# MoE tail of the ViT tower: the gated second-layer biases move from before the expert loop to the last expert pair, the accumulator shares the residual's buffer, and layer1/layer2 are reordered at expert ends

A Trainium2 kernel in raw Bass, reviewed for correctness before it was run.

## The reference

~~~python
import numpy as np
import jax
import jax.numpy as jnp
def _softmax(x, axis=-1):
    return jax.nn.softmax(x, axis=axis)
def _gelu(x):
    return jax.nn.gelu(x, approximate=True)
def _silu(x):
    return jax.nn.silu(x)
def _sigmoid(x):
    return jax.nn.sigmoid(x)
def _layernorm(x, axis=-1, eps=1e-05):
    m = jnp.mean(x, axis=axis, keepdims=True)
    v = jnp.var(x, axis=axis, keepdims=True)
    return (x - m) / jnp.sqrt(v + eps)
def _scatter_add(tgt, idx, src, axis=0):
    return tgt.at[idx].add(src)
def _segment_sum(src, seg, n):
    return jax.ops.segment_sum(src, seg, n)
kernel_name = 'mk_vit_tower_d1_tok_img768_r4_afa6cb'
def setup_inputs(seed: int=0):
    np.random.seed(seed)
    _w = jnp.asarray
    def _rec_inputs():
        import jax
        import jax.numpy as jnp
        _rk = jax.random.key(seed)
        x = -0.000348323 + 0.999952 * jax.random.normal(jax.random.fold_in(_rk, 1), (8, 3, 128, 128), jnp.float32)
        return x
    x = _rec_inputs()
    def _L0_tok_setup():
        import jax, jax.numpy as jnp
        import numpy as np
        PATCH = 16
        DIM = 192
        LN_EPS = 1e-05
        def _spt_forward(x, ln_gamma, ln_beta, w, b):
            B, C, H, W = x.shape
            p = PATCH
            x_right = jnp.pad(x, ((0, 0), (0, 0), (0, 0), (1, 0)))[:, :, :, :-1]
            x_left = jnp.pad(x, ((0, 0), (0, 0), (0, 0), (0, 1)))[:, :, :, 1:]
            x_down = jnp.pad(x, ((0, 0), (0, 0), (1, 0), (0, 0)))[:, :, :-1, :]
            x_up = jnp.pad(x, ((0, 0), (0, 0), (0, 1), (0, 0)))[:, :, 1:, :]
            xc = jnp.concatenate((x, x_right, x_left, x_down, x_up), axis=1)
            C5 = 5 * C
            h, wgrid = (H // p, W // p)
            tokens = xc.reshape(B, C5, h, p, wgrid, p)
            tokens = tokens.transpose(0, 2, 4, 3, 5, 1)
            tokens = tokens.reshape(B, h * wgrid, p * p * C5)
            mean = jnp.mean(tokens, axis=-1, keepdims=True)
            var = jnp.var(tokens, axis=-1, keepdims=True)
            normed = (tokens - mean) * jax.lax.rsqrt(var + LN_EPS) * ln_gamma + ln_beta
            return jnp.einsum('bnd,de->bne', normed, w) + b
        key = jax.random.key(seed)
        k1, k2 = jax.random.split(key)
        B, C, H, W = (32, 3, 96, 96)
        patch_dim = PATCH * PATCH * 5 * C
        x = jax.random.normal(k1, (B, C, H, W), dtype=jnp.float32)
        ln_gamma = jnp.ones((patch_dim,), dtype=jnp.float32)
        ln_beta = jnp.zeros((patch_dim,), dtype=jnp.float32)
        w = jax.random.normal(k2, (patch_dim, DIM), dtype=jnp.float32) * patch_dim ** (-0.5)
        b = jnp.zeros((DIM,), dtype=jnp.float32)
        return {'x': x, 'ln_gamma': ln_gamma, 'ln_beta': ln_beta, 'w': w, 'b': b}
    _L0_tok_all = _L0_tok_setup()
    _L0_tok_in = {k: v for k, v in _L0_tok_all.items() if k in ('ln_gamma', 'ln_beta', 'w', 'b')}
    del _L0_tok_all
    def _L0_attn_setup():
        import jax, jax.numpy as jnp
        import numpy as np
        B, S, D = (2, 512, 192)
        H, STRIDE = (12, 8)
        HD = D // H
        def _stride_mask(S, stride, causal):
            i = jnp.arange(S)[:, None]
            j = jnp.arange(S)[None, :]
            strided = j % stride == 0
            if causal:
                strided = strided & (j <= i)
            return strided | (j == i) | (j == i - 1)
        key = jax.random.key(seed)
        k0, k1, k2 = jax.random.split(key, 3)
        x = jax.random.normal(k0, (B, S, D), dtype=jnp.float32)
        qkv_w = jax.random.normal(k1, (3 * D, D), dtype=jnp.float32) * 0.02
        qkv_b = jnp.zeros((3 * D,), dtype=jnp.float32)
        out_w = jax.random.normal(k2, (D, D), dtype=jnp.float32) * 0.02
        out_b = jnp.zeros((D,), dtype=jnp.float32)
        return {'x': x, 'qkv_w': qkv_w, 'qkv_b': qkv_b, 'out_w': out_w, 'out_b': out_b}
    _L0_attn_all = _L0_attn_setup()
    _L0_attn_in = {k: v for k, v in _L0_attn_all.items() if k in ('qkv_w', 'qkv_b', 'out_w', 'out_b')}
    del _L0_attn_all
    def _L0_ffn_setup():
        import jax, jax.numpy as jnp
        import numpy as np
        E, C, F, K = (8, 192, 768, 2)
        key = jax.random.key(seed)
        k0, k1, k2, k3 = jax.random.split(key, 4)
        B, T = (8, 512)
        return {'x': jax.random.normal(k0, (B, T, C), jnp.float32), 'router_w': jax.random.normal(k1, (E, C), jnp.float32) * 0.02, 'w1': jax.random.normal(k2, (E, C, F), jnp.float32) * 0.02, 'b1': jnp.zeros((E, F), jnp.float32), 'w2': jax.random.normal(k3, (E, F, C), jnp.float32) * 0.02, 'b2': jnp.zeros((E, C), jnp.float32)}
    _L0_ffn_all = _L0_ffn_setup()
    _L0_ffn_in = {k: v for k, v in _L0_ffn_all.items() if k in ('router_w', 'w1', 'b1', 'w2', 'b2')}
    del _L0_ffn_all
    return {'x': x, 'L0_tok_ln_gamma': _L0_tok_in['ln_gamma'], 'L0_tok_ln_beta': _L0_tok_in['ln_beta'], 'L0_tok_w': _L0_tok_in['w'], 'L0_tok_b': _L0_tok_in['b'], 'L0_attn_qkv_w': _L0_attn_in['qkv_w'], 'L0_attn_qkv_b': _L0_attn_in['qkv_b'], 'L0_attn_out_w': _L0_attn_in['out_w'], 'L0_attn_out_b': _L0_attn_in['out_b'], 'L0_ffn_router_w': _L0_ffn_in['router_w'], 'L0_ffn_w1': _L0_ffn_in['w1'], 'L0_ffn_b1': _L0_ffn_in['b1'], 'L0_ffn_w2': _L0_ffn_in['w2'], 'L0_ffn_b2': _L0_ffn_in['b2']}
def reference(x, L0_tok_ln_gamma, L0_tok_ln_beta, L0_tok_w, L0_tok_b, L0_attn_qkv_w, L0_attn_qkv_b, L0_attn_out_w, L0_attn_out_b, L0_ffn_router_w, L0_ffn_w1, L0_ffn_b1, L0_ffn_w2, L0_ffn_b2):
    import jax
    import jax.numpy as jnp
    def _L0_tok_ref(x, ln_gamma, ln_beta, w, b):
        import jax, jax.numpy as jnp
        import numpy as np
        PATCH = 16
        DIM = 192
        LN_EPS = 1e-05
        def _spt_forward(x, ln_gamma, ln_beta, w, b):
            B, C, H, W = x.shape
            p = PATCH
            x_right = jnp.pad(x, ((0, 0), (0, 0), (0, 0), (1, 0)))[:, :, :, :-1]
            x_left = jnp.pad(x, ((0, 0), (0, 0), (0, 0), (0, 1)))[:, :, :, 1:]
            x_down = jnp.pad(x, ((0, 0), (0, 0), (1, 0), (0, 0)))[:, :, :-1, :]
            x_up = jnp.pad(x, ((0, 0), (0, 0), (0, 1), (0, 0)))[:, :, 1:, :]
            xc = jnp.concatenate((x, x_right, x_left, x_down, x_up), axis=1)
            C5 = 5 * C
            h, wgrid = (H // p, W // p)
            tokens = xc.reshape(B, C5, h, p, wgrid, p)
            tokens = tokens.transpose(0, 2, 4, 3, 5, 1)
            tokens = tokens.reshape(B, h * wgrid, p * p * C5)
            mean = jnp.mean(tokens, axis=-1, keepdims=True)
            var = jnp.var(tokens, axis=-1, keepdims=True)
            normed = (tokens - mean) * jax.lax.rsqrt(var + LN_EPS) * ln_gamma + ln_beta
            return jnp.einsum('bnd,de->bne', normed, w) + b
        return _spt_forward(x, ln_gamma, ln_beta, w, b)
    def _L0_attn_ref(x, qkv_w, qkv_b, out_w, out_b):
        import jax, jax.numpy as jnp
        import numpy as np
        B, S, D = (2, 512, 192)
        H, STRIDE = (12, 8)
        HD = D // H
        def _stride_mask(S, stride, causal):
            i = jnp.arange(S)[:, None]
            j = jnp.arange(S)[None, :]
            strided = j % stride == 0
            if causal:
                strided = strided & (j <= i)
            return strided | (j == i) | (j == i - 1)
        Bx, Sx, Dx = x.shape
        qkv = x @ qkv_w.T + qkv_b
        qkv = qkv.reshape(Bx, Sx, 3, H, HD)
        q, k, v = jnp.transpose(qkv, (2, 0, 3, 1, 4))
        scale = HD ** (-0.5)
        attn = jnp.einsum('bhid,bhjd->bhij', q, k) * scale
        mask = _stride_mask(Sx, STRIDE, True)
        attn = jnp.where(mask[None, None], attn, -jnp.inf)
        a = jax.nn.softmax(attn, axis=-1)
        a = jnp.nan_to_num(a, nan=0.0)
        out = jnp.einsum('bhij,bhjd->bhid', a, v)
        out = jnp.transpose(out, (0, 2, 1, 3)).reshape(Bx, Sx, Dx)
        return out @ out_w.T + out_b
    def _L0_ffn_ref(x, router_w, w1, b1, w2, b2):
        import jax, jax.numpy as jnp
        import numpy as np
        E, C, F, K = (8, 192, 768, 2)
        B, T, Cc = x.shape
        flat = x.reshape(-1, Cc)
        logits = flat @ router_w.T
        probs = jax.nn.softmax(logits.astype(jnp.float32), axis=-1)
        top_w, top_i = jax.lax.top_k(probs, K)
        top_w = (top_w / top_w.sum(-1, keepdims=True)).astype(x.dtype)
        out = jnp.zeros_like(flat)
        for e in range(E):
            w_e = jnp.sum(top_w * (top_i == e), axis=-1)[:, None]
            h = jax.nn.gelu(flat @ w1[e] + b1[e], approximate=False)
            out = out + w_e * (h @ w2[e] + b2[e])
        return out.reshape(B, T, Cc)
    h = _L0_tok_ref(x, L0_tok_ln_gamma, L0_tok_ln_beta, L0_tok_w, L0_tok_b)
    h = h + _L0_attn_ref(_layernorm(h, axis=-1), L0_attn_qkv_w, L0_attn_qkv_b, L0_attn_out_w, L0_attn_out_b)
    h = h + _L0_ffn_ref(_layernorm(h, axis=-1), L0_ffn_router_w, L0_ffn_w1, L0_ffn_b1, L0_ffn_w2, L0_ffn_b2)
    return h
_drawn_inputs = setup_inputs
def setup_inputs(seed=0):
    import zlib
    import numpy as np
    out = dict(_drawn_inputs(seed))
    spreads = {'L0_tok_ln_gamma': (1.0, 0.2),
     'L0_tok_ln_beta': (0.0, 0.1),
     'L0_tok_b': (0.0, 0.1),
     'L0_attn_qkv_b': (0.0, 0.288),
     'L0_attn_out_b': (0.0, 0.1),
     'L0_ffn_b1': (0.0, 0.39),
     'L0_ffn_b2': (0.0, 0.1)}
    factors = {}
    for name, (base, spread) in spreads.items():
        noise = np.random.default_rng([zlib.crc32(name.encode()), seed]).standard_normal(out[name].shape)
        drawn = base * np.exp(spread * noise) if base else spread * noise
        out[name] = jnp.asarray(drawn.astype(out[name].dtype))
    for name, factor in factors.items():
        out[name] = (out[name] * factor).astype(out[name].dtype)
    return out
~~~

## The kernel before

This version passed the check below.

Parts that the change does not touch are left out, as marked.

~~~python
from contextlib import ExitStack
import concourse.bass as bass
from concourse import mybir
F32 = mybir.dt.float32
F32R = mybir.dt.float32r
U32 = mybir.dt.uint32
ALU = mybir.AluOpType
ACT = mybir.ActivationFunctionType
AX_X = mybir.AxisListType.X
P = 128
PATCH = 16
LN_EPS = 1e-5
HEADS = 12
STRIDE = 8
NEG = -1e30
def vit_tower(nc, x, tok_gamma, tok_beta, tok_w, tok_b, qkv_w, qkv_b, out_w, out_b,
              router_w, w1, b1, w2, b2, out):
    B, C, IMG, _ = x.shape
    D = tok_w.shape[1]
    E, _, F = w1.shape
    GRID = IMG // PATCH
    S = GRID * GRID
    T = B * S
    TT = T // P
    HD = D // HEADS
    NK = S // STRIDE
    SHIFTS = 5
    FEAT = SHIFTS * C * PATCH * PATCH
    QR = PATCH // 2
    REM = D - P
    FC = F // P
    SPAN = 3 * D + D + E
    OUT0, ROUT0 = 3 * D, 4 * D
    WROWS = 96
    HALO = 112
    NX = 8
    LMH = 2 * D + 2
    HIGH0 = D + 2
    STAGE = 2 * F + FC * D
    assert (D, HD, S, T, E, F) == (192, 16, 64, 512, 8, 768)
    with ExitStack() as ctx:
        def sb(name, shape, dt=F32):
            return ctx.enter_context(nc.sbuf_tensor(name, shape, dt))
        def sem(name):
            return ctx.enter_context(nc.semaphore(name))
        ps = ctx.enter_context(nc.psum_tensor("ps", [P, 8, 512], F32))
# ... lines 47 to 49 left out
        from_left = sb("from_left", [P, P])
        ident = band[:, BAND0:BAND0 + P]
        ones_f = sb("ones_f", [P, P])
        ones_r = sb("ones_r", [P, P], F32R)
# ... lines 54 to 83 left out
        sq_halo = halo[:, 2 * T:].rearrange("p (k t) -> p k t", k=2)
        W1H, W1L, W1R, W2S = 0, F, 2 * F, 3 * F
        wsplit = [sb(f"wsplit{i}", [P, 3 * F + FC * 2 * D], F32R) for i in range(2)]
        wlmh = wsplit[1][:, 0:NX * LMH].rearrange("p (k n) -> p k n", k=NX)
        stage0 = sb("stage0", [P, STAGE])
        staged = [stage0[:, :], early[:, 0:STAGE]]
        mcol = sb("mcol", [P, 2, 2])
        u_part = sb("u_part", [P, D])
        u_sum = sb("u_sum", [P, D])
        bias_row = sb("bias_row", [P, D])
        tokb_row = sb("tokb_row", [P, D])
        qkvb_row = sb("qkvb_row", [P, 3 * D])
        outb_row = sb("outb_row", [P, D])
        st4 = sb("st4", [P, 6, TT])
        h_raw = sb("h", [P, TT * D])
        h = h_raw[:, :].rearrange("p (t d) -> p t d", t=TT)
        PICK0, PICKW = HALO - QR, 2 * HALO - QR
        pick_left, pick_right, pick_last = (h_raw[:, n * PICKW:(n + 1) * PICKW] for n in range(3))
        t_a = sb("t_a", [P, TT, D])
        raw = sb("raw", [P, 9 * 2 * P])
        wraw = raw[0:WROWS, :].rearrange("p (n d) -> p n d", n=9)
        hb, acc = (raw[:, n * TT * D:(n + 1) * TT * D].rearrange("p (t d) -> p t d", t=TT) for n in range(2))
        wat = sb("wat", [P, 3, SPAN], F32R)
        b1raw = sb("b1raw", [E * FC, P])
        b1t = sb("b1t", [P, E * FC])
        b2sb = sb("b2sb", [E, D])
        bqk = sb("bqk", [P, 4])
        bn = sb("bn", [P, 2, TT, 6])
        mv = sb("mv", [P, 2, TT, 2])
        ve = sb("ve", [P, 2, TT])
        rs = sb("rs", [P, 2, TT])
        norm = sb("norm", [P, TT * 2 * P])
        n1 = n2 = norm[:, :].rearrange("p (t n) -> p t n", t=TT)
        tiles = [a.rearrange("p (w q x) -> p w q x", w=GRID, q=QR)
                 for a in (stage0[:, 0:TT * 2 * P], stage0[:, TT * 2 * P:2 * TT * 2 * P], norm[:, :])]
        NT0 = 2
        nt = sb("nt", [P, 4, NT0 + T], F32R)
        kv = shifted[:, 0:TT * 4 * D].rearrange("p (t s n) -> p t s n", t=TT, s=2)
        vbd = shifted[:, TT * 4 * D:TT * 4 * D + B * D].rearrange("p (b n) -> p b n", b=B)
        qtok = shifted[:, TT * 4 * D + B * D:TT * 4 * D + B * D + TT * D].rearrange("p (t n) -> p t n", t=TT)
        kb = halo[:, 0:4 * D].rearrange("p (r s n) -> p r s n", r=2, s=2)
        prod = halo[:, 4 * D:8 * D].rearrange("p (r s n) -> p r s n", r=2, s=2)
        qb = halo[:, 8 * D:10 * D].rearrange("p (r n) -> p r n", r=2)
        qt = sq[:, 0, :, :]
        kts = sq[:, 1, 0, 0:2 * S].rearrange("p (k n) -> p k n", k=2)
        kbd_a = sq[:, 1, 1, :].rearrange("p (b g j) -> p b g j", b=B, g=8)
        kbd_b = sq[:, 2, 0, 0:B * 4 * NK].rearrange("p (b g j) -> p b g j", b=B, g=4)
        NS = NK + 2
        sc = sb("sc", [P, TT, NS, HEADS])
        pr = sb("pr", [P, TT, NS, HEADS])
        mx = sb("mx", [P, TT, HEADS])
        den = sb("den", [P, TT, HEADS])
        rden = sb("rden", [P, TT, HEADS])
        ptsb = sb("ptsb", [WROWS, 2, P])
        ao = merge[:, 0:TT * 2 * P].rearrange("p (t n) -> p t n", t=TT)
        aot = big_r[:, 0:4 * T].rearrange("p (k t) -> p k t", k=4)
        h2 = merge[:, TT * 2 * P:TT * (2 * P + D)].rearrange("p (t n) -> p t n", t=TT)
        n2t = big_r[:, 4 * T:8 * T].rearrange("p (k t) -> p k t", k=4)
        g_hi = big_r[:, 8 * T:12 * T].rearrange("p (k t) -> p k t", k=4)
        g_lo = big_r[:, 12 * T:16 * T].rearrange("p (k t) -> p k t", k=4)
        NG = 4
        gf = early[:, STAGE:STAGE + NG * T].rearrange("p (k t) -> p k t", k=NG)
        lg = sb("lg", [P, TT, E])
        ex = sb("ex", [P, TT, E])
        top = sb("top", [P, TT, 8])
        topi = sb("topi", [P, TT, 8], U32)
        topf = sb("topf", [P, TT, 8])
        oh = sb("oh", [P, 2, TT, E])
        gs = sb("gs", [P, 2, TT])
        gates = sb("gates", [P, TT, E])
        gt = halo[0:E, 0:T].rearrange("e (t p) -> e t p", t=TT)
        lgt = halo[0:E, T:2 * T]
        d_img, d_gb, d_halo_w = sem("d_img"), sem("d_gb"), sem("d_halo_w")
        d_wsh = [[sem(f"d_wsh{half}_{s}") for s in range(SHIFTS)] for half in range(2)]
        d_bqk, c_edge, c_pick, s_wdup = sem("d_bqk"), sem("c_edge"), sem("c_pick"), sem("s_wdup")
        d_rows, d_small = sem("d_rows"), sem("d_small")
        d_stage = [sem("d_stage0"), sem("d_stage1")]
        d_out = sem("d_out")
        c_halo0, c_gath0, c_pool, c_band, c_shiftm, c_ones, c_mask = (
# ... lines 163 to 171 left out
        s_t1, s_t2, s_h = sem("s_t1"), sem("s_t2"), sem("s_h")
        s_bn, s_mv, s_ve, s_rs, s_n = (sem(n) for n in ("s_bn", "s_mv", "s_ve", "s_rs", "s_n"))
        s_hb, s_tile, s_vs, s_vssb = sem("s_hb"), sem("s_tile"), sem("s_vs"), sem("s_vssb")
        s_nt, s_nhi, s_nlo = sem("s_nt"), sem("s_nhi"), sem("s_nlo")
        s_qt, s_qtsb, s_kbd = sem("s_qt"), sem("s_qtsb"), sem("s_kbd")
        s_vps, s_vbd = sem("s_vps"), sem("s_vbd")
        s_tok, s_kvsb = sem("s_tok"), sem("s_kvsb")
        s_kb, s_prod, s_near, s_sps, s_sc, s_mx, s_sub, s_exp = (
            sem(n) for n in ("s_kb", "s_prod", "s_near", "s_sps", "s_sc", "s_mx", "s_sub", "s_exp"))
        s_rden, s_ptps, s_pt, s_pv, s_pvn, s_o = (
            sem(n) for n in ("s_rden", "s_ptps", "s_pt", "s_pv", "s_pvn", "s_o"))
        s_ao = sem("s_ao")
        s_at, s_ahi, s_alo, s_op, s_h2 = (sem(n) for n in ("s_at", "s_ahi", "s_alo", "s_op", "s_h2"))
        s_n2t, s_n2hi, s_n2lo = sem("s_n2t"), sem("s_n2hi"), sem("s_n2lo")
        s_rt, s_gmax, s_gsub, s_gexp, s_gtop, s_gidx, s_goh, s_gden, s_gate = (
            sem(n) for n in ("s_rt", "s_gmax", "s_gsub", "s_gexp", "s_gtop", "s_gidx", "s_goh", "s_gden", "s_gate"))
        s_gtps, s_gt, s_b2, s_acc0 = sem("s_gtps"), sem("s_gt"), sem("s_b2"), sem("s_acc0")
        s_mm1, s_gelu, s_ghi, s_glo, s_mm2 = (sem(n) for n in ("s_mm1", "s_gelu", "s_ghi", "s_glo", "s_mm2"))
        s_w1hi, s_w2hi, s_w1lo, s_w2lo = (sem(n) for n in ("s_w1hi", "s_w2hi", "s_w1lo", "s_w2lo"))
        s_acc = sem("s_acc")
        s_rl, s_rlsb = sem("s_rl"), sem("s_rlsb")
        s_evl, s_w1m, s_dve = sem("s_evl"), sem("s_w1m"), sem("s_dve")
        block = ctx.enter_context(nc.Block())
        XB = [1, 2, 3, 4, 5, 6]
        HB = [1, 2, 3, 4]
        WB = [5, 6, 5, 6]
        EMB0, SQB, UB, BETAB = 1, 7, 0, 7
        SQ0 = 256
        GBH0 = 96
        LAG = 3
        HPB = [0, 1, 2, 3]
        AB = [4, 5, 6, 7]
        WGROUPS = [(0, 0, 4, 0), (1, 0, 4, 0), (0, 4, 4, 384), (1, 4, 4, 384)]
        XGROUPS = 2 * C
        def gather_halo(eng, k):
            px = img.rearrange("p c q (w x) -> p w c q x", x=PATCH)
            g = nc.vector
            q_edge = QR - 1 if k == 0 else 0
            g.tensor_copy(halo_g[:, k, 1:GRID, 0:3 * QR].rearrange("p w (c q) -> p w c q", c=C),
                          px[:, 0:GRID - 1, :, :, PATCH - 1]).then_inc(s_gather, 1)
            g.tensor_copy(halo_g[:, k, 0:GRID - 1, 3 * QR:6 * QR].rearrange("p w (c q) -> p w c q", c=C),
                          px[:, 1:GRID, :, :, 0]).then_inc(s_gather, 1)
            g.tensor_copy(halo_g[:, k, :, 64:HALO].rearrange("p w (c x) -> p w c x", c=C),
                          px[:, :, :, q_edge, :]).then_inc(s_gather, 1)
        GATHERS = 3
        def retile(copy_op, c):
            copy_op(tiles[c], img[:, c].rearrange("p q (w x) -> p w q x", x=PATCH)).then_inc(s_tile, 1)
        def split_low(pool, e, slot):
            st, ws = staged[slot], wsplit[slot]
            pool.wait_ge(s_w1hi, e * 2 + 1)
            nc.gpsimd.tensor_tensor(ws[:, W1L:W1L + F], st[:, 0:F], ws[:, W1H:W1H + F].bitcast(F32),
                                    ALU.subtract).then_inc(s_w1m, 1)
            pool.wait_ge(s_w1m, e + 1)
# ... lines 225 to 232 left out
        def copy(o, a):
            return nc.scalar.activation(o, a, ACT.Copy)
        def split_high(slot, part):
            st, ws = staged[slot], wsplit[slot]
            if part < 2:
                to = (W1H, W1R)[part]
# ... lines 239 to 243 left out
        def small_dmas(sp):
# ... lines 245 to 253 left out
            for n, (o, m) in enumerate(((0, P), (P, REM), (D, P), (D + P, REM))):
                sp.dma_start(bqk[0:m, n:n + 1], qkv_b[o:o + m].unsqueeze(1),
                             allow_slow_non_contiguous=True).then_inc(d_bqk, 16)
            sp.dma_start(b2sb[:], b2).then_inc(d_bqk, 16)
        SMALL_DMAS, BQK_DMAS = 4, 5
        def triple(dst, x_of, w_of, x_stationary):
# ... lines 260 to 265 left out
        HALO_W_DMAS = 3 * C
        def load_expert(sp, e, slot):
            st = staged[slot]
            w1e, w2e = w1[bass.ds(e, 1)], w2[bass.ds(e, 1)]
            sp.dma_start(st[:, 0:F], w1e[:, 0:P, :].rearrange("o p f -> (o p) f")).then_inc(d_stage[slot], 16)
            for half in range(2):
                sp.dma_start(st[half * REM:half * REM + REM, F:2 * F],
                             w1e[:, P:D, :].rearrange("o p f -> (o p) f")).then_inc(d_stage[slot], 16)
            sp.dma_start(st[:, 2 * F:].rearrange("p (c n) -> p c n", c=FC),
                         w2e.rearrange("o (c p) n -> (o p) c n", p=P)).then_inc(d_stage[slot], 16)
        STAGE_DMAS = 4
        @block.sync
        def _(sp):
# ... lines 279 to 282 left out
            OFF = [0, 1, -1, PATCH, -PATCH]
            sp.wait_ge(c_edge, 4)
            for half in range(2):
                for s in range(SHIFTS):
                    lo = half * P + OFF[s]
                    first, last = max(0, lo), min(2 * P, lo + P)
                    sp.dma_start(wsh[first - lo:last - lo, s, half],
                                 wv[first:last, s * C * D:(s + 1) * C * D]).then_inc(d_wsh[half][s], 16)
            sp.wait_ge(c_halo0, 1)
            pv = tok_w.rearrange("(k y x s c) e -> y x s c k e", k=2, x=PATCH, s=SHIFTS, c=C)
# ... lines 293 to 304 left out
            with sp.Fori(1, E // 2) as i:
                for slot in range(2):
                    sp.wait_ge(s_w1lo, i * 2 + slot - 1)
                    sp.wait_ge(s_w2lo, i * 2 + slot - 1)
                    load_expert(sp, i * 2 + slot, slot)
            for t in range(TT):
                sp.wait_ge(s_acc, E * TT + t + 1)
                sp.dma_start(out[t * 2:t * 2 + 2].rearrange("b s d -> (b s) d"),
                             acc[:, t]).then_inc(d_out, 16)
            sp.wait_ge(d_out, 16 * TT)
        @block.gpsimd
        def _(pool):
# ... lines 317 to 377 left out
            for c in range(1, C):
                pool.wait_ge(s_xsq, 2 * c + 2)
                for half in range(2):
                    if c > 1:
                        pool.wait_ge(s_sqsum, 2 * (c - 2) + half + 1)
                    nc.gpsimd.tensor_tensor(sq[:, 0, half], sq[:, 0, half], sq[:, c, half],
                                            ALU.add).then_inc(s_sqsum, 1)
            pool.wait_ge(s_hsq, 1)
            nc.gpsimd.tensor_tensor(sq_halo[0:HALO, 0], sq_halo[0:HALO, 0], sq_halo[0:HALO, 1],
                                    ALU.add).then_inc(s_sqsum, 1)
            pool.wait_ge(c_ones, 4)
            pool.wait_ge(s_stat, 1)
# ... lines 390 to 398 left out
            nc.gpsimd.tensor_tensor(hb[:], h[:], outb_row[:, :].unsqueeze(1).broadcast_to([P, TT, D]),
                                    ALU.add).then_inc(s_hb, 1)
            for t in range(TT):
                pool.wait_ge(s_ve, TT + t + 1)
# ... lines 403 to 409 left out
        def _(act):
# ... lines 411 to 499 left out
            act.wait_ge(s_gsub, 1)
            nc.scalar.activation(ex[:], lg[:], ACT.Exp).then_inc(s_gexp, 1)
            def pair(i, last):
                for j in range(2 * FC):
                    k, f, slot = i * (2 * FC) + j, j % FC, j // FC
# ... lines 505 to 511 left out
                    if f == 0:
                        act.wait_ge(d_stage[1 - slot], (i + 1 + slot) * (16 * STAGE_DMAS))
                    if f in (0, 1, 3, 4):
                        split_high(1 - slot, (0, 1, None, 2, 3)[f])
# ... lines 516 to 519 left out
        def _(pe):
# ... lines 521 to 578 left out
            def embed(chunks):
                for ch in chunks:
                    if ch % C == 0:
                        pe.wait_ge(s_wlo, ch // C + 1)
                    K = P if ch < 2 * C else HALO
# ... lines 584 to 617 left out
            for n, (rem, r0, nr, _) in enumerate(WGROUPS):
                if n >= 2:
                    pe.wait_ge(s_watlo, n - 1)
                for r in range(nr):
                    mm = nc.tensor.transpose(ps[:, WB[n], r * WROWS:(r + 1) * WROWS],
                                             wraw[:, r0 + r, rem * P:(rem + 1) * P], ident[0:WROWS, 0:WROWS])
                if r0:
                    mm = nc.tensor.transpose(ps[:, WB[n], 384:384 + E], wraw[0:E, 8, rem * P:(rem + 1) * P],
                                             ident[0:E, 0:E])
                if n == 3:
                    mm = nc.tensor.transpose(ps[:, WB[n], 400:400 + E * FC], b1raw[:], ident[0:E * FC, 0:E * FC])
                mm.then_inc(s_watps, 1)
            embed(range(C, 2 * C))
# ... lines 631 to 633 left out
            def transposes(src, ready, count, banks, done):
                for r in range(2):
                    for t in range(TT):
                        if r == 0:
                            pe.wait_ge(ready, count(t))
                        mm = nc.tensor.transpose(ps[:, banks[r], t * P:(t + 1) * P], src[:, t, r * P:(r + 1) * P],
                                                 ident)
                    mm.then_inc(done, 1)
            pe.wait_ge(s_watlo, 4)
# ... lines 643 to 657 left out
            triple(ps[:, 3, S:2 * S], nx(strided), wx_(slice(D + P, D + 2 * P)), False).then_inc(s_qt, 1)
            triple(ps[0:S, 4, 0:D], nx(strided), wx_(slice(2 * D, 3 * D)), True).then_inc(s_vs, 1)
            def token_major(t):
                b0 = 3 * (t % 2)
# ... lines 662 to 669 left out
                before = slice(NT0 + t * P - 1, NT0 + (t + 1) * P - 1)
                triple(ps[:, b0, 0:2 * D], nx(own), wx_(slice(D, 3 * D)), True)
                triple(ps[:, b0 + 1, 0:2 * D], nx(before), wx_(slice(D, 3 * D)), True)
                triple(ps[:, b0 + 2, 0:D], nx(own), wx_(slice(0, D)), True).then_inc(s_tok, 1)
            token_major(0)
            token_major(1)
            pe.wait_ge(s_vssb, 1)
            for b in range(B):
                bank, off = 6 + (b // 2) % 2, (b % 2) * D
                if b >= 4 and b % 2 == 0:
                    pe.wait_ge(s_vbd, b // 2 - 1)
                mm = nc.tensor.matmul(ps[0:WROWS, bank, off:off + D], key_rep[:, b].rearrange("p j g -> p (j g)"),
                                      v_s[:], start=True, stop=True)
                if b % 2:
                    mm.then_inc(s_vps, 1)
# ... lines 685 to 688 left out
            for t in range(TT):
                if t >= 1:
                    pe.wait_ge(s_pvn, t)
                for n in range(2):
# ... lines 693 to 695 left out
                    nc.tensor.matmul(ps[rows, 6, 0:64], qt[:, 0, tok],
                                     kbd_a[:, b].rearrange("p g j -> p (g j)"), start=True, stop=True)
                    mm = nc.tensor.matmul(ps[rows, 6, 64:96], qt[0:REM, 1, tok],
                                          kbd_b[0:REM, b].rearrange("p g j -> p (g j)"), start=True, stop=True)
                mm.then_inc(s_sps, 1)
                pe.wait_ge(s_exp, t + 1)
                if t >= 1:
                    pe.wait_ge(s_pt, t)
                nc.tensor.transpose(ps[0:WROWS, 7, 0:P], pr[:, t, 0:NK].rearrange("p j g -> p (j g)"), ident).then_inc(s_ptps, 1)
                pe.wait_ge(s_pt, t + 1)
                for n in range(2):
                    b = 2 * t + n
                    mm = nc.tensor.matmul(ps[n * S:(n + 1) * S, 6, 128:128 + D], ptsb[:, t % 2, n * S:(n + 1) * S],
                                          vbd[0:WROWS, b], start=True, stop=True)
                mm.then_inc(s_pv, 1)
            transposes(ao, s_ao, lambda t: t + 1, (0, 1), s_at)
            pe.wait_ge(s_ahi, 2)
            pe.wait_ge(s_alo, 2)
            for t in range(TT):
                tok = slice(t * P, (t + 1) * P)
                triple(ps[:, 2 + t, 0:D], lambda a: aot[:, a, tok], wx_(slice(OUT0, OUT0 + D)), True)\
                    .then_inc(s_op, 1)
            transposes(n2, s_n, lambda t: 2 * TT + 2 * t + 2, (0, 1), s_n2t)
# ... lines 719 to 721 left out
            def layer1(i, j):
# ... lines 723 to 727 left out
                offs = (W1H, W1L, W1R)
                triple(ps[:, HPB[j % 4], :], lambda a: n2t[:, a, :],
                       lambda b: ws[:, offs[b] + c0:offs[b] + c0 + P], False).then_inc(s_mm1, 1)
            def layer2(i, j):
                f, slot = j % FC, j // FC
                w2c = wsplit[slot][:, W2S + f * 2 * D:W2S + (f + 1) * 2 * D]
                if f == 0:
                    pe.wait_ge(s_w2lo, i * 2 + slot + 1)
                pe.wait_ge(s_glo, i * (2 * FC) + j + 1)
                for t in range(TT):
                    tok = slice(t * P, (t + 1) * P)
                    if f == 0:
                        pe.wait_ge(s_acc, (i * 2 + slot) * TT + t + 1)
                    nc.tensor.matmul(ps[:, AB[t], 0:2 * D], g_hi[:, j % NG, tok], w2c,
                                     start=(f == 0), stop=False)
                    nc.tensor.matmul(ps[:, AB[t], D:2 * D], g_lo[:, j % NG, tok], w2c[:, D:],
                                     start=False, stop=(f == FC - 1)).then_inc(s_mm2, 1)
            layer1(0, 0)
            pe.wait_ge(s_rlsb, 1)
            for t in range(TT):
                mm = nc.tensor.transpose(ps[:, 7, t * E:(t + 1) * E], lgt[:, t * P:(t + 1) * P], ident[0:E, 0:E])
            mm.then_inc(s_rt, 1)
            for j in range(1, LAG):
                layer1(0, j)
            pe.wait_ge(s_gate, 1)
            for t in range(TT):
                mm = nc.tensor.transpose(ps[0:E, AB[0], t * P:(t + 1) * P], gates[:, t], ident)
            mm.then_inc(s_gtps, 1)
            pe.wait_ge(s_gt, 1)
            for t in range(TT):
                nc.tensor.matmul(ps[:, AB[t], 0:D], gt[:, t], b2sb[:], start=True, stop=True).then_inc(s_b2, 1)
            def steps(i, last):
                for j in range(2 * FC):
                    if j + LAG < 2 * FC:
                        layer1(i, j + LAG)
                    elif not last:
                        layer1(i + 1, j + LAG - 2 * FC)
                    layer2(i, j)
            with pe.Fori(0, E // 2 - 1) as i:
                steps(i, False)
            steps(E // 2 - 1, True)
        @block.vector
        def _(dve):
            def tt(o, a, b, op):
                return nc.vector.tensor_tensor(o, a, b, op)
            for edge in (wsh[0:32, 2, 0], wsh[0:32, 4, 0], wsh[96:P, 1, 1], wsh[96:P, 3, 1]):
                nc.vector.memset(edge, 0.0).then_inc(c_edge, 1)
            nc.vector.memset(w_halo[:], 0.0).then_inc(c_halo0, 1)
            dve.wait_ge(s_gbps, 1)
            nc.vector.tensor_copy(gb[:, :, 1:], ps[:, 0, 0:2 * (SHIFTS - 1) * 9]
                                  .rearrange("p (h s k) -> p h s k", h=2, s=SHIFTS - 1)).then_inc(s_gb, 1)
            nc.vector.tensor_copy(gb[:, :, 0].rearrange("p h (k c) -> p h k c", c=C),
                                  gb_nat[:, :, :, 0:C]).then_inc(s_gb, 1)
            dve.wait_ge(s_gb, 2)
            nc.vector.tensor_reduce(mcol[:], gb[:, :, :, 6:8].rearrange("p h s k -> p h k s"), AX_X,
                                    ALU.add).then_inc(s_m, 1)
            dve.wait_ge(s_m, 1)
            nc.vector.tensor_copy(wlmh[:, 0:2 * C, D:D + 2].rearrange("p (h c) k -> p h c k", h=2),
                                  mcol[:, :, :].unsqueeze(2).broadcast_to([P, 2, C, 2])).then_inc(s_m, 1)
# ... lines 787 to 812 left out
            for half in range(2):
                for s in range(SHIFTS):
                    dve.wait_ge(d_wsh[half][s], 16)
                    for c in range(C):
# ... lines 817 to 821 left out
                        else:
                            dve.wait_ge(s_merge, half * C * SHIFTS + (s - 1) * C + c + 1)
                            ins = nc.vector.scalar_tensor_tensor(out=dst, in0=src, scalar=gam, in1=dst,
                                                                 op0=ALU.mult, op1=ALU.add)
                        ins.then_inc(s_merge, 1)
                if half == 1:
# ... lines 828 to 843 left out
            n_chain = [0]
            def link(ins):
                n_chain[0] += 1
                ins.then_inc(s_dve, 1)
                dve.wait_ge(s_dve, n_chain[0])
            dve.wait_ge(c_mask, E)
            link(nc.vector.tensor_reduce(mask[:, 0:NK], tri_p[:], AX_X, ALU.add))
            link(nc.vector.tensor_reduce(mask[:, NK:], near[:], AX_X, ALU.min))
            for n, (rem, _, _, col) in enumerate(WGROUPS):
                width = 384 if col == 0 else SPAN - 384
# ... lines 854 to 859 left out
            dve.wait_ge(d_rows, 16 * 3)
            tt(bias_row[:], ps[:, BETAB, 0:D], tokb_row[:], ALU.add).then_inc(s_urow, 1)
            dve.wait_ge(s_emb, 1)
            dve.wait_ge(s_u, 1)
            tt(u_sum[:], ps[:, UB, HIGH0:LMH], u_part[:], ALU.add).then_inc(s_urow, 1)
            dve.wait_ge(s_emb, 2)
            link(nc.vector.tensor_scalar(st4[:, 0].unsqueeze(2), ps[:, EMB0:EMB0 + TT, D:D + 1], -1.0 / FEAT, None,
                                         ALU.mult))
            link(nc.vector.tensor_scalar(st4[:, 1], ps[:, SQB, SQ0:SQ0 + 2 * TT:2], 1.0 / FEAT, None, ALU.mult))
            link(tt(st4[:, 2], st4[:, 0], st4[:, 0], ALU.mult))
            link(tt(st4[:, 3], st4[:, 1], st4[:, 2], ALU.subtract))
            nc.vector.tensor_scalar(st4[:, 4], st4[:, 3], LN_EPS, None, ALU.add).then_inc(s_stat, 1)
            dve.wait_ge(s_urow, 2)
            for t in range(TT):
                nc.vector.scalar_tensor_tensor(out=t_a[:, t], in0=u_sum[:], scalar=st4[:, 0, t:t + 1],
                                               in1=ps[:, EMB0 + t, HIGH0:LMH], op0=ALU.mult,
                                               op1=ALU.add).then_inc(s_t1, 1)
            for t in range(TT):
                dve.wait_ge(s_t1, t + 1)
                tt(t_a[:, t], t_a[:, t], ps[:, EMB0 + t, 0:D], ALU.add).then_inc(s_t2, 1)
            dve.wait_ge(s_pow, 1)
            for t in range(TT):
                dve.wait_ge(s_t2, t + 1)
                nc.vector.scalar_tensor_tensor(out=h[:, t], in0=t_a[:, t], scalar=st4[:, 5, t:t + 1],
                                               in1=bias_row[:], op0=ALU.mult, op1=ALU.add).then_inc(s_h, 1)
            def layer_norm(which, src, ready, dst):
                base = which * TT
# ... lines 887 to 892 left out
                for t in range(TT):
                    dve.wait_ge(s_mv, base + t + 1)
                    nc.vector.tensor_scalar(ve[:, which, t:t + 1], mv[:, which, t, 1:2], LN_EPS, None,
                                            ALU.add).then_inc(s_ve, 1)
                for t in range(TT):
                    dve.wait_ge(s_rs, base + t + 1)
# ... lines 899 to 913 left out
            def near_scores(t):
                dve.wait_ge(s_kvsb, 3 * t + 3)
                r = t % 2
                tt(kb[:, r], kv[:, t, :, 0:D], qkvb_row[:, D:2 * D].unsqueeze(1).broadcast_to([P, 2, D]),
                   ALU.add).then_inc(s_kb, 1)
                tt(qb[:, r], qtok[:, t], qkvb_row[:, 0:D], ALU.add).then_inc(s_kb, 1)
                dve.wait_ge(s_kb, 2 * t + 2)
                tt(prod[:, r], kb[:, r], qb[:, r].unsqueeze(1).broadcast_to([P, 2, D]),
                   ALU.mult).then_inc(s_prod, 1)
                dve.wait_ge(s_prod, t + 1)
                nc.vector.tensor_reduce(sc[:, t, NK:],
                                        prod[:, r].rearrange("p s (g d) -> p s g d", d=HD), AX_X,
                                        ALU.add).then_inc(s_near, 1)
            def v_blocks(n):
                dve.wait_ge(s_vps, n + 1)
# ... lines 929 to 940 left out
            for t in range(TT):
# ... lines 942 to 944 left out
                tt(sc[:, t, 0:NK], ps[:, 6, 0:HEADS * NK].rearrange("p (g j) -> p j g", j=NK), m3[:, 0:NK],
                   ALU.add).then_inc(s_sc, 1)
                tt(sc[:, t, NK:], sc[:, t, NK:], m3[:, NK:], ALU.add).then_inc(s_sc, 1)
                dve.wait_ge(s_sc, 2 * t + 2)
                nc.vector.tensor_reduce(mx[:, t], sc[:, t].rearrange("p s g -> p g s"), AX_X,
# ... lines 950 to 953 left out
                dve.wait_ge(s_exp, t + 1)
                link(nc.vector.tensor_reduce(den[:, t], pr[:, t].rearrange("p s g -> p g s"), AX_X, ALU.add))
                nc.vector.reciprocal(rden[:, t], den[:, t]).then_inc(s_rden, 1)
                link(tt(prod[:, t % 2].rearrange("p s (g d) -> p s g d", d=HD),
                        kv[:, t, :, D:].rearrange("p s (g d) -> p s g d", d=HD),
                        pr[:, t, NK:].unsqueeze(3).broadcast_to([P, 2, HEADS, HD]),
                        ALU.mult))
                link(tt(prod[:, t % 2, 0], prod[:, t % 2, 0], prod[:, t % 2, 1], ALU.add))
                dve.wait_ge(s_pv, t + 1)
                tt(prod[:, t % 2, 1], prod[:, t % 2, 0], ps[:, 6, 128:128 + D], ALU.add).then_inc(s_pvn, 1)
                dve.wait_ge(s_pvn, t + 1)
                dve.wait_ge(s_rden, t + 1)
                link(tt(prod[:, t % 2, 0].rearrange("p (g d) -> p g d", d=HD),
                        prod[:, t % 2, 1].rearrange("p (g d) -> p g d", d=HD),
                        rden[:, t].unsqueeze(2).broadcast_to([P, HEADS, HD]), ALU.mult))
                tt(ao[:, t, 0:D], prod[:, t % 2, 0], qkvb_row[:, 2 * D:], ALU.add).then_inc(s_o, 1)
            low_parts(s_ahi, (0, 1), aot, s_alo)
            dve.wait_ge(s_hb, 1)
            for t in range(TT):
                dve.wait_ge(s_op, t + 1)
                tt(h2[:, t], hb[:, t], ps[:, 2 + t, 0:D], ALU.add).then_inc(s_h2, 1)
            layer_norm(1, h2, s_h2, n2)
            low_parts(s_n2hi, (0, 1), n2t, s_n2lo)
            dve.wait_ge(s_rt, 1)
            link(nc.vector.tensor_copy(lg[:, :, :], ps[:, 7, 0:TT * E].rearrange("p (t e) -> p t e", t=TT)))
            link(nc.vector.tensor_reduce(gs[:, 0], lg[:], AX_X, ALU.max))
            tt(lg[:], lg[:], gs[:, 0].unsqueeze(2).broadcast_to([P, TT, E]), ALU.subtract).then_inc(s_gsub, 1)
            dve.wait_ge(s_gexp, 1)
            for t in range(TT):
                nc.vector.max(top[:, t], ex[:, t]).then_inc(s_gtop, 1)
            for t in range(TT):
                dve.wait_ge(s_gtop, t + 1)
                nc.vector.max_index(topi[:, t], top[:, t], ex[:, t]).then_inc(s_gidx, 1)
            dve.wait_ge(s_gidx, TT)
            link(nc.vector.tensor_copy(topf[:], topi[:]))
            iota3 = iota_e[:, :].unsqueeze(1).broadcast_to([P, TT, E])
            for n in range(2):
                link(tt(oh[:, n], iota3, topf[:, :, n:n + 1].broadcast_to([P, TT, E]), ALU.is_equal))
                link(tt(oh[:, n], oh[:, n], top[:, :, n:n + 1].broadcast_to([P, TT, E]), ALU.mult))
            link(tt(oh[:, 0], oh[:, 0], oh[:, 1], ALU.add))
            link(tt(gs[:, 0], top[:, :, 0], top[:, :, 1], ALU.add))
            link(nc.vector.reciprocal(gs[:, 1], gs[:, 0]))
            tt(gates[:], oh[:, 0], gs[:, 1].unsqueeze(2).broadcast_to([P, TT, E]), ALU.mult).then_inc(s_gate, 1)
            dve.wait_ge(s_gtps, 1)
            nc.vector.tensor_copy(gt[:], ps[0:E, AB[0], :].rearrange("e (t p) -> e t p", t=TT)).then_inc(s_gt, 1)
            for t in range(TT):
                dve.wait_ge(s_b2, t + 1)
                tt(acc[:, t], h2[:, t], ps[:, AB[t], 0:D], ALU.add).then_inc(s_acc, 1)
            def low_hidden(i, j):
                dve.wait_ge(s_ghi, i * (2 * FC) + j + 1)
                tt(g_lo[:, j % NG], gf[:, j % NG], g_hi[:, j % NG].bitcast(F32), ALU.subtract).then_inc(s_glo, 1)
            def add_expert(e):
                for t0 in range(0, TT, 2):
                    for t in (t0, t0 + 1):
                        dve.wait_ge(s_mm2, e * (FC * TT) + (FC - 1) * TT + t + 1)
                        nc.vector.scalar_tensor_tensor(out=t_a[:, t], in0=ps[:, AB[t], 0:D],
                                                       scalar=gates[:, t, bass.ds(e, 1)], in1=acc[:, t],
                                                       op0=ALU.mult, op1=ALU.add).then_inc(s_evl, 1)
                    for t in (t0, t0 + 1):
                        dve.wait_ge(s_evl, e * TT + t + 1)
                        nc.vector.scalar_tensor_tensor(out=acc[:, t], in0=ps[:, AB[t], D:2 * D],
                                                       scalar=gates[:, t, bass.ds(e, 1)], in1=t_a[:, t],
                                                       op0=ALU.mult, op1=ALU.add).then_inc(s_acc, 1)
            def pair(i, last):
                for slot in range(2):
                    for j in range(LAG, FC + LAG):
                        if j == FC + LAG - 1:
                            add_expert(i * 2 + slot)
                        if not (last and slot == 1 and j >= FC):
                            low_hidden(i, slot * FC + j)
            for j in range(LAG):
                low_hidden(0, j)
            with dve.Fori(0, E // 2 - 1) as i:
                pair(i, False)
            pair(E // 2 - 1, True)
_INS = ["x", "L0_tok_ln_gamma", "L0_tok_ln_beta", "L0_tok_w", "L0_tok_b", "L0_attn_qkv_w", "L0_attn_qkv_b",
        "L0_attn_out_w", "L0_attn_out_b", "L0_ffn_router_w", "L0_ffn_w1", "L0_ffn_b1", "L0_ffn_w2", "L0_ffn_b2"]
def kernel(**inputs):
    import numpy as np
    import concourse.bacc as bacc
    from concourse.bass_utils import run_bass_kernel_spmd
    nc = bacc.Bacc("TRN2", target_bir_lowering=False, num_devices=1)
    arrays, args = {}, []
    for name in _INS:
        a = np.ascontiguousarray(inputs[name])
        arrays[f"in_{name}"] = a
        args.append(nc.dram_tensor(f"in_{name}", a.shape, mybir.dt.from_np(a.dtype), kind="ExternalInput").ap())
    b = inputs["x"].shape[0]
    d = inputs["L0_tok_w"].shape[1]
    s = (inputs["x"].shape[2] // PATCH) ** 2
    out = nc.dram_tensor("out", (b, s, d), F32, kind="ExternalOutput").ap()
# ... lines 1045 to 1048 left out
~~~

## The change

The gate transposes and gated `b2` matmuls no longer sit between the router and the first expert, so the PE can go straight on with expert work. The residual `h2` serves directly as `acc`, and the bias term is added once, just before the last expert is folded in, through hidden-layer banks that are idle by then. The router's copy out of bank 7 now gives `s_acc` its first `TT` counts, so all later waits keep their numbers. At the last chunk of each expert `layer2` goes ahead of the next `layer1`, which lets the accumulation on the Vector engine start earlier.

~~~diff
--- before.py
+++ after.py
@@ -101,9 +101,9 @@
         pick_left, pick_right, pick_last = (h_raw[:, n * PICKW:(n + 1) * PICKW] for n in range(3))
         t_a = sb("t_a", [P, TT, D])
         raw = sb("raw", [P, 9 * 2 * P])
         wraw = raw[0:WROWS, :].rearrange("p (n d) -> p n d", n=9)
-        hb, acc = (raw[:, n * TT * D:(n + 1) * TT * D].rearrange("p (t d) -> p t d", t=TT) for n in range(2))
+        hb = raw[:, 0:TT * D].rearrange("p (t d) -> p t d", t=TT)
         wat = sb("wat", [P, 3, SPAN], F32R)
         b1raw = sb("b1raw", [E * FC, P])
         b1t = sb("b1t", [P, E * FC])
         b2sb = sb("b2sb", [E, D])
@@ -137,8 +137,9 @@
         ptsb = sb("ptsb", [WROWS, 2, P])
         ao = merge[:, 0:TT * 2 * P].rearrange("p (t n) -> p t n", t=TT)
         aot = big_r[:, 0:4 * T].rearrange("p (k t) -> p k t", k=4)
         h2 = merge[:, TT * 2 * P:TT * (2 * P + D)].rearrange("p (t n) -> p t n", t=TT)
+        acc = h2
         n2t = big_r[:, 4 * T:8 * T].rearrange("p (k t) -> p k t", k=4)
         g_hi = big_r[:, 8 * T:12 * T].rearrange("p (k t) -> p k t", k=4)
         g_lo = big_r[:, 12 * T:16 * T].rearrange("p (k t) -> p k t", k=4)
         NG = 4
@@ -189,8 +190,9 @@
         s_mm1, s_gelu, s_ghi, s_glo, s_mm2 = (sem(n) for n in ("s_mm1", "s_gelu", "s_ghi", "s_glo", "s_mm2"))
         s_w1hi, s_w2hi, s_w1lo, s_w2lo = (sem(n) for n in ("s_w1hi", "s_w2hi", "s_w1lo", "s_w2lo"))
         s_acc = sem("s_acc")
         s_rl, s_rlsb = sem("s_rl"), sem("s_rlsb")
+        s_b2add = sem("s_b2add")
         s_evl, s_w1m, s_dve = sem("s_evl"), sem("s_w1m"), sem("s_dve")
         block = ctx.enter_context(nc.Block())
         XB = [1, 2, 3, 4, 5, 6]
         HB = [1, 2, 3, 4]
@@ -199,8 +201,9 @@
         SQ0 = 256
         GBH0 = 96
         LAG = 3
         HPB = [0, 1, 2, 3]
+        GTB = HPB[(2 * FC - LAG - 1) % 4]
         AB = [4, 5, 6, 7]
         WGROUPS = [(0, 0, 4, 0), (1, 0, 4, 0), (0, 4, 4, 384), (1, 4, 4, 384)]
         XGROUPS = 2 * C
         def gather_halo(eng, k):
@@ -748,22 +751,30 @@
                 mm = nc.tensor.transpose(ps[:, 7, t * E:(t + 1) * E], lgt[:, t * P:(t + 1) * P], ident[0:E, 0:E])
             mm.then_inc(s_rt, 1)
             for j in range(1, LAG):
                 layer1(0, j)
-            pe.wait_ge(s_gate, 1)
-            for t in range(TT):
-                mm = nc.tensor.transpose(ps[0:E, AB[0], t * P:(t + 1) * P], gates[:, t], ident)
-            mm.then_inc(s_gtps, 1)
-            pe.wait_ge(s_gt, 1)
-            for t in range(TT):
-                nc.tensor.matmul(ps[:, AB[t], 0:D], gt[:, t], b2sb[:], start=True, stop=True).then_inc(s_b2, 1)
+            def gated_biases():
+                for t in range(TT):
+                    nc.tensor.matmul(ps[:, HPB[t // 2], (t % 2) * D:(t % 2 + 1) * D], gt[:, t], b2sb[:],
+                                     start=True, stop=True).then_inc(s_b2, 1)
             def steps(i, last):
                 for j in range(2 * FC):
+                    if j % FC == FC - 1:
+                        layer2(i, j)
                     if j + LAG < 2 * FC:
                         layer1(i, j + LAG)
                     elif not last:
                         layer1(i + 1, j + LAG - 2 * FC)
-                    layer2(i, j)
+                    if j % FC < FC - 1:
+                        layer2(i, j)
+                    if last and j == 2 * FC - LAG - 1:
+                        pe.wait_ge(s_gate, 1)
+                        for t in range(TT):
+                            mm = nc.tensor.transpose(ps[0:E, HPB[j % 4], t * P:(t + 1) * P], gates[:, t], ident)
+                        mm.then_inc(s_gtps, 1)
+                    if last and j == 2 * FC - LAG:
+                        pe.wait_ge(s_gt, 1)
+                        gated_biases()
             with pe.Fori(0, E // 2 - 1) as i:
                 steps(i, False)
             steps(E // 2 - 1, True)
         @block.vector
@@ -974,9 +985,11 @@
                 tt(h2[:, t], hb[:, t], ps[:, 2 + t, 0:D], ALU.add).then_inc(s_h2, 1)
             layer_norm(1, h2, s_h2, n2)
             low_parts(s_n2hi, (0, 1), n2t, s_n2lo)
             dve.wait_ge(s_rt, 1)
-            link(nc.vector.tensor_copy(lg[:, :, :], ps[:, 7, 0:TT * E].rearrange("p (t e) -> p t e", t=TT)))
+            nc.vector.tensor_copy(lg[:, :, :], ps[:, 7, 0:TT * E].rearrange("p (t e) -> p t e", t=TT))\
+                .then_inc(s_acc, TT)
+            dve.wait_ge(s_acc, TT)
             link(nc.vector.tensor_reduce(gs[:, 0], lg[:], AX_X, ALU.max))
             tt(lg[:], lg[:], gs[:, 0].unsqueeze(2).broadcast_to([P, TT, E]), ALU.subtract).then_inc(s_gsub, 1)
             dve.wait_ge(s_gexp, 1)
             for t in range(TT):
@@ -993,13 +1006,16 @@
             link(tt(oh[:, 0], oh[:, 0], oh[:, 1], ALU.add))
             link(tt(gs[:, 0], top[:, :, 0], top[:, :, 1], ALU.add))
             link(nc.vector.reciprocal(gs[:, 1], gs[:, 0]))
             tt(gates[:], oh[:, 0], gs[:, 1].unsqueeze(2).broadcast_to([P, TT, E]), ALU.mult).then_inc(s_gate, 1)
-            dve.wait_ge(s_gtps, 1)
-            nc.vector.tensor_copy(gt[:], ps[0:E, AB[0], :].rearrange("e (t p) -> e t p", t=TT)).then_inc(s_gt, 1)
-            for t in range(TT):
-                dve.wait_ge(s_b2, t + 1)
-                tt(acc[:, t], h2[:, t], ps[:, AB[t], 0:D], ALU.add).then_inc(s_acc, 1)
+            def add_biases():
+                dve.wait_ge(s_gtps, 1)
+                nc.vector.tensor_copy(gt[:], ps[0:E, GTB, :].rearrange("e (t p) -> e t p", t=TT)).then_inc(s_gt, 1)
+                for t in range(TT):
+                    dve.wait_ge(s_b2, t + 1)
+                    tt(acc[:, t], acc[:, t], ps[:, HPB[t // 2], (t % 2) * D:(t % 2 + 1) * D],
+                       ALU.add).then_inc(s_b2add, 1)
+                dve.wait_ge(s_b2add, TT)
             def low_hidden(i, j):
                 dve.wait_ge(s_ghi, i * (2 * FC) + j + 1)
                 tt(g_lo[:, j % NG], gf[:, j % NG], g_hi[:, j % NG].bitcast(F32), ALU.subtract).then_inc(s_glo, 1)
             def add_expert(e):
@@ -1017,8 +1033,10 @@
             def pair(i, last):
                 for slot in range(2):
                     for j in range(LAG, FC + LAG):
                         if j == FC + LAG - 1:
+                            if last and slot == 1:
+                                add_biases()
                             add_expert(i * 2 + slot)
                         if not (last and slot == 1 and j >= FC):
                             low_hidden(i, slot * FC + j)
             for j in range(LAG):
~~~

## The check

The check is the build for the chip, then a run in the instruction-level simulator with its race detector on. The run must end, and the outputs must be finite and agree with the reference within bounds. The ways it can end:

A. it passes
B. a data race: two accesses to the same memory (SBUF, PSUM or DRAM) that nothing orders, a PSUM bank conflict among them
C. a semaphore race: a wait that different increments can meet, or an increment or clear that is not ordered with a wait and can change what the wait sees
D. deadlock or hang: instructions wait on each other for ever, whether the build finds the cycle, the simulator stops, or the run times out
E. NaN or inf turns up in an output or on the way
F. wrong values: finite, but they differ from the reference by more than the check allows
G. a read of memory that was never written or still holds another tile's data, or an access out of bounds
H. the build refuses the kernel: no space, an operand or instruction that the hardware rules do not allow, or a check of the builder such as low-precision accumulation
I. the chip stops the program with an error

## The review, before the run

Numbers used: TT=4, FC=6, LAG=3, D=192, E=8, HPB=[0,1,2,3], AB=[4,5,6,7], GTB=HPB[8%4]=0.

**PSUM banks of the gated biases (riskiest).** Formerly matmul t wrote `ps[:, AB[t], 0:D]`, one bank per t. Now it writes `ps[:, HPB[t // 2], (t % 2) * D:...]`. So t=0 and t=1 share bank 0, and t=2 and t=3 share bank 1. Each matmul still carries its own `.then_inc(s_b2, 1)`, and `gated_biases` issues all four with no wait between them.

On the Vector engine, `dve.wait_ge(s_b2, t + 1)` lets the t=0 add read bank 0, columns 0:192, as soon as the first matmul completes. The PE is then writing bank 0, columns 192:384, on the same 128 partitions. Nothing orders that read against the t=1 write, and t=2 against t=3 has the same shape in bank 1.

The columns are disjoint, but the Trainium skill's PSUM page says two engines collide per bank and 32-partition quadrant, whatever the address. The overlap is real: the Vector engine has nothing to do but wait on `s_b2`, and the next fp32 matmul follows at once. Visible older code signals once per shared bank, as in `if b % 2: mm.then_inc(s_vps, 1)` or the single increment after the `lg` transposes. The same care is missing here. Waiting for `s_b2 >= 2 * (t // 2) + 2` would close it.

**Same-bank data.** The second `start=True` clears only written-bits, and the t=0 block is not accumulated further, so the values survive.

**Bank 0 for the gate transposes.** They follow `layer2(3, 8)`, which waited on `s_glo` for step 8, hence on the gelu that read bank 0. Safe. The `gt` copy is ordered by `s_gtps` and `s_gt`.

**Bank 1 for the biases.** `layer2(3, 9)` has waited for step 9's low part, so its gelu read is over. Steps 10 and 11 use banks 2 and 3. Safe.

**`s_acc` counts.** The copy gives 4 and each expert gives 4, for 36 in all. `layer2` for expert e waits for 4e+t+1, and output waits for 33 to 36. These match. The first wait also protects bank 7 from `layer2(0, 0)` until the router copy has read it. An increment of 4 from a compute instruction is unusual beside the skill's "by 1" guidance, which leaves a small build risk.

**`gates` on the Vector engine.** The old `s_gtps` wait ordered the write before `add_expert(0)`. Now a later `low_hidden`, through `s_glo`, the PE and `s_mm2`, orders it. In-order completion makes that enough, but it is thinner than the file's `link` habit.

**`acc = h2`.** The norm's reads of `h2` finish before `n2` is transposed, hence before any expert. The bias add is ordered after expert 6 by `s_acc`, PE and `s_gtps`. `dve.wait_ge(s_b2add, TT)` guards the read in expert 7. The definition of `merge` is not shown; a later overwrite looks unlikely.

**Deadlock.** The Vector engine runs `low_hidden` 9, 10 and 11 before `add_biases`. Those need only layer1 up to 11, issued at j=8 before the PE waits on `s_gt` at j=9. The transposes that release `s_gtps` are also at j=8. With `layer2(5)` ahead of `layer1(8)`, `add_expert` needs only `layer2(5)`, and `low_hidden(8)` comes after it. No cycle.

**Numerics and shapes.** The same terms are summed in another order. `[8, 128]` transposes and `[128, 192]` outputs fit their banks, since 512 and 384 of 512 columns are used. No unwritten read was found.

**Least trust:** the per-matmul `s_b2` handoff in the shared banks.

A 8%, B 79%, C 2%, D 2%, E 1%, F 2%, G 1%, H 4%, I 1%.

Forecast: B.

## The result

The version failed with a data race.

~~~text
PsumBankConflict: PSUM bank conflict (core 0): DVE READ(ps) and the earlier PE WRITE(ps) both use PSUM bank 0, partitions 0-31, and nothing orders them: the earlier instruction is PE instruction #983 and engine DVE is only synchronized with PE instructions through #982. Two engines may not access one 2048-byte PSUM bank within the same 32-partition quadrant at the same time, reads included and whether or not their bytes overlap (here partitions 0-127 on PE and 0-127 on DVE): the bank is one single-ported RAM per partition and the hardware does not arbitrate. On trn2 the NEFF runs to completion and NRT reports TRAINIUM_NC_ERROR_TYPE_PSUM_COLLISION (NRT_EXEC_COMPLETED_WITH_ERR, code 1004), a colliding read can return corrupted data and a colliding Activation or DVE write is mostly dropped; measured for every pairing of a PE write, an Activation read or write and a DVE read or write in one block, clean across quadrants and across banks. Order the two with a semaphore wait, or put them on different banks. (neuron-cc's scheduler fences such pairs, in a pass concourse does not run; Tile serializes the accesses to each PSUM bank.)
Prior Instruction I-1564 :  PE Matmult out=[dt.float32@ps_set+192:[[4096, 128], [1, 192]]] in=[dt.float32@b2sb_set:[[192, 8], [1, 192]], dt.float32@halo_set+128:[[2048, 8], [1, 128]]] start_tensor_calc=True stop_tensor_calc=True tile_size=(32, 128) tile_position=(0, 0)  update:S[s_b2]++1
Current Instruction I-2244 : DVE TensorTensor wait:S[s_b2]>=1 out=[dt.float32@merge_set+1024:[[1920, 128], [1, 192]]] in=[dt.float32@merge_set+1024:[[1920, 128], [1, 192]], dt.float32@ps_set:[[4096, 128], [1, 192]]] op=AluOpType.add  update:S[s_b2add]++1
~~~

## The repair

A later version passed the same check. Against the failing version:

~~~diff
--- before.py
+++ after.py
@@ -1005,19 +1005,19 @@
                 link(tt(oh[:, n], oh[:, n], top[:, :, n:n + 1].broadcast_to([P, TT, E]), ALU.mult))
             link(tt(oh[:, 0], oh[:, 0], oh[:, 1], ALU.add))
             link(tt(gs[:, 0], top[:, :, 0], top[:, :, 1], ALU.add))
             link(nc.vector.reciprocal(gs[:, 1], gs[:, 0]))
             tt(gates[:], oh[:, 0], gs[:, 1].unsqueeze(2).broadcast_to([P, TT, E]), ALU.mult).then_inc(s_gate, 1)
             def add_biases():
                 dve.wait_ge(s_gtps, 1)
                 nc.vector.tensor_copy(gt[:], ps[0:E, GTB, :].rearrange("e (t p) -> e t p", t=TT)).then_inc(s_gt, 1)
                 for t in range(TT):
-                    dve.wait_ge(s_b2, t + 1)
+                    dve.wait_ge(s_b2, t // 2 * 2 + 2)
                     tt(acc[:, t], acc[:, t], ps[:, HPB[t // 2], (t % 2) * D:(t % 2 + 1) * D],
                        ALU.add).then_inc(s_b2add, 1)
                 dve.wait_ge(s_b2add, TT)
             def low_hidden(i, j):
                 dve.wait_ge(s_ghi, i * (2 * FC) + j + 1)
                 tt(g_lo[:, j % NG], gf[:, j % NG], g_hi[:, j % NG].bitcast(F32), ALU.subtract).then_inc(s_glo, 1)
             def add_expert(e):
                 for t0 in range(0, TT, 2):
                     for t in (t0, t0 + 1):
~~~

## Why

**The fault.** The change moved the gated second-layer biases from four banks into two. Before it, matmul t wrote `ps[:, AB[t], 0:D]`, one bank per t, so a reader that waited for `s_b2` to reach `t + 1` never shared a bank with a later bias matmul.

After it, the matmul writes `ps[:, HPB[t // 2], (t % 2) * D:(t % 2 + 1) * D]`. With `HPB = [0, 1, 2, 3]`, t=0 and t=1 share bank 0, and t=2 and t=3 share bank 1. The reader kept its old threshold, `dve.wait_ge(s_b2, t + 1)`.

**Order of events.**
1. `gated_biases()` issues four matmuls with no wait between them, each adding one to `s_b2`.
2. When the t=0 matmul completes, `s_b2` is 1. The t=0 add in `add_biases` may start and reads bank 0, columns 0 to 191, on partitions 0-127.
3. The t=1 matmul writes columns 192 to 383 of the same bank and partitions. Neither engine waits for the other here.

The message fits instruction for instruction:
- The DVE instruction carries `wait:S[s_b2]>=1` and reads `ps_set` from its start.
- Its output is at `merge_set+1024`. The offset is `TT * 2 * P` = 1024, where `h2`, and so `acc[:, 0]`, begins.
- The PE instruction writes at `ps_set+192` with `update:S[s_b2]++1`, which is the t=1 matmul.
- The wait covers PE "only" through #982, and the conflicting write is #983, the next one.

The columns do not overlap. The checker objects because a bank is guarded per 32-partition quadrant, whatever the bytes.

**The repair.** One line changes: the threshold becomes `t // 2 * 2 + 2`, which is 2, 2, 4, 4 for t = 0 to 3. Each add now waits until both bias matmuls in its bank have completed.

While the DVE reads bank 0, the PE may still be writing bank 1, which is a different bank. No later PE instruction writes bank 0 or 1: the bias matmuls come at j=9 of the last `steps`, where `j + LAG < 2 * FC` is false and `last` is true. Only `layer2` for j=10 and j=11 follows, and it writes the `AB` banks.

This cures the fault. It adds the missing order and hides nothing from the checker; the data and the bank layout stay the same.

**What had nothing to do with it.** The repaired version keeps the following as they were and passes:
- `acc = h2`;
- the `.then_inc(s_acc, TT)` on the `lg` copy;
- the gate transposes in bank `GTB`;
- the new order of `layer1` and `layer2`;
- the `s_b2add` wait.

**What is not settled.** The run names only the pair in bank 0. By the same arithmetic the t=2 add (wait for 3) and the t=3 matmul conflict in bank 1, but no message shows that. The report also says the pair is unordered; it does not say how long the two would overlap in time.

## On a chip

It can do harm on a chip. The Trainium skill's page "PSUM — Partial Sum Buffer" reports that a TensorE write against a VectorE read in one bank and quadrant raised `PSUM_COLLISION` on 20 of 20 executes when the two engines' access streams overlapped, disjoint columns included, that the run ends with status 1004, and that the colliding reader mostly gets wrong data, which here would go into `acc`. This kernel itself was not run on a chip, so whether the two accesses meet in time there is not shown.

## The review in hindsight

The review was right, in letter and in place. The deciding step was to write out the banks per t, "t=0 and t=1 share bank 0, and t=2 and t=3 share bank 1", and to set that beside the unchanged `dve.wait_ge(s_b2, t + 1)`. It then judged the conflict by bank and quadrant and did not let the disjoint columns excuse it. Its proposed threshold, `2 * (t // 2) + 2`, equals the one in the repair.

It also compared the new code with `if b % 2: mm.then_inc(s_vps, 1)`, which signals only after the second of two matmuls in one bank.

One sentence claims more than the code shows: "The overlap is real". What the code shows, and what the tool reported, is that nothing orders the two accesses; how they fall in time was not measured. The build doubt about an increment of 4 on a compute instruction did not come true, since the repaired version keeps it and passes.

## What to carry to other kernels

When outputs that each had a PSUM bank are packed several to a bank, recount every wait on the producer's semaphore: a reader on another engine must be ordered against every write to its bank and quadrant, not only after the write to its own columns. Disjoint columns do not make two engines safe within one bank and 32-partition quadrant. List, for each index, the bank written and the threshold waited for, and check that no later access to that bank by another engine lies beyond the threshold without an order of its own.
